# Transpose, copy and degree-count work of the adjacency build spread over the windows of the next tile, with new transpose groups and new limits for choosing the build path

A Trainium2 kernel in raw Bass, reviewed for correctness before it was run.

## The reference

~~~python
import numpy as np
import jax
import jax.numpy as jnp
def _softmax(x, axis=-1):
    return jax.nn.softmax(x, axis=axis)
def _gelu(x):
    return jax.nn.gelu(x, approximate=True)
def _silu(x):
    return jax.nn.silu(x)
def _sigmoid(x):
    return jax.nn.sigmoid(x)
def _layernorm(x, axis=-1, eps=1e-05):
    m = jnp.mean(x, axis=axis, keepdims=True)
    v = jnp.var(x, axis=axis, keepdims=True)
    return (x - m) / jnp.sqrt(v + eps)
def _scatter_add(tgt, idx, src, axis=0):
    return tgt.at[idx].add(src)
def _segment_sum(src, seg, n):
    return jax.ops.segment_sum(src, seg, n)
kernel_name = 'mk_gnn_resnorm_d2_gnn_r32_d7d7f8'
def setup_inputs(seed: int=0):
    np.random.seed(seed)
    _w = jnp.asarray
    def _rec_inputs():
        import jax
        import jax.numpy as jnp
        _gk = jax.random.key(seed)
        x = -0.0002117 + 1 * jax.random.normal(jax.random.fold_in(_gk, 1), (3125, 256), jnp.float32)
        src = jax.random.randint(jax.random.fold_in(_gk, 2), (50000,), 0, 3125, jnp.int32)
        dst = jax.random.randint(jax.random.fold_in(_gk, 3), (50000,), 0, 3125, jnp.int32)
        _o = jnp.argsort(dst, stable=True)
        src = src[_o]
        dst = dst[_o]
        return (x, src, dst)
    x, src, dst = _rec_inputs()
    def _L0_gnn_setup():
        import jax, jax.numpy as jnp
        import numpy as np
        N = 3125
        E = 100000
        IN_DIM = 256
        def _edge_vals(rows):
            deg = jnp.zeros((N,), dtype=jnp.float32).at[rows].add(1.0)
            deg = jnp.where(deg == 0, 1.0, deg)
            return 1.0 / deg[rows]
        def _layer(x, rows, cols, vals, W, b):
            neigh = jax.ops.segment_sum(vals[:, None] * x[cols], rows, num_segments=N)
            cat = jnp.concatenate([x, neigh], axis=1)
            return jax.nn.relu(cat @ W.T + b)
        key = jax.random.key(seed)
        k1, k2, k3, k4, k5 = jax.random.split(key, 5)
        features = jax.random.normal(k1, (N, IN_DIM), dtype=jnp.float32)
        rows = jax.random.randint(k2, (E,), 0, N, dtype=jnp.int64)
        cols = jax.random.randint(k3, (E,), 0, N, dtype=jnp.int64)
        s0 = 1.0 / np.sqrt(2 * IN_DIM)
        W0 = jax.random.normal(k4, (256, 2 * IN_DIM), dtype=jnp.float32) * s0
        b0 = jnp.zeros((256,), dtype=jnp.float32)
        s1 = 1.0 / np.sqrt(2 * 256)
        W1 = jax.random.normal(k5, (256, 2 * 256), dtype=jnp.float32) * s1
        b1 = jnp.zeros((256,), dtype=jnp.float32)
        return {'features': features, 'rows': rows, 'cols': cols, 'W0': W0, 'b0': b0, 'W1': W1, 'b1': b1}
    _L0_gnn_all = _L0_gnn_setup()
    _L0_gnn_in = {k: v for k, v in _L0_gnn_all.items() if k in ('W0', 'b0', 'W1', 'b1')}
    del _L0_gnn_all
    def _L1_gnn_setup():
        import jax, jax.numpy as jnp
        import numpy as np
        N = 3125
        E = 50000
        IN_FEATS = 256
        OUT_FEATS = 256
        MAXK = 32
        def _maxk(x, k):
            _, idx = jax.lax.top_k(x, k)
            rows = jnp.arange(x.shape[0])[:, None]
            mask = jnp.zeros_like(x).at[rows, idx].set(1.0)
            return x * mask
        key = jax.random.key(seed)
        k1, k2, k3, k4, k5 = jax.random.split(key, 5)
        feat = jax.random.normal(k1, (N, IN_FEATS), dtype=jnp.float32)
        W_self = jax.random.normal(k2, (IN_FEATS, OUT_FEATS), dtype=jnp.float32) * (1.0 / np.sqrt(IN_FEATS))
        W_neigh = jax.random.normal(k3, (IN_FEATS, OUT_FEATS), dtype=jnp.float32) * (1.0 / np.sqrt(IN_FEATS))
        src = jax.random.randint(k4, (E,), 0, N, dtype=jnp.int64)
        dst = jax.random.randint(k5, (E,), 0, N, dtype=jnp.int64)
        return {'feat': feat, 'W_self': W_self, 'W_neigh': W_neigh, 'src': src, 'dst': dst}
    _L1_gnn_all = _L1_gnn_setup()
    _L1_gnn_in = {k: v for k, v in _L1_gnn_all.items() if k in ('W_self', 'W_neigh')}
    del _L1_gnn_all
    return {'x': x, 'src': src, 'dst': dst, 'L0_gnn_W0': _L0_gnn_in['W0'], 'L0_gnn_b0': _L0_gnn_in['b0'], 'L0_gnn_W1': _L0_gnn_in['W1'], 'L0_gnn_b1': _L0_gnn_in['b1'], 'L1_gnn_W_self': _L1_gnn_in['W_self'], 'L1_gnn_W_neigh': _L1_gnn_in['W_neigh']}
def reference(x, src, dst, L0_gnn_W0, L0_gnn_b0, L0_gnn_W1, L0_gnn_b1, L1_gnn_W_self, L1_gnn_W_neigh):
    import jax
    import jax.numpy as jnp
    def _L0_gnn_ref(features, rows, cols, W0, b0, W1, b1):
        import jax, jax.numpy as jnp
        import numpy as np
        N = 3125
        E = 100000
        IN_DIM = 256
        def _edge_vals(rows):
            deg = jnp.zeros((N,), dtype=jnp.float32).at[rows].add(1.0)
            deg = jnp.where(deg == 0, 1.0, deg)
            return 1.0 / deg[rows]
        def _layer(x, rows, cols, vals, W, b):
            neigh = jax.ops.segment_sum(vals[:, None] * x[cols], rows, num_segments=N)
            cat = jnp.concatenate([x, neigh], axis=1)
            return jax.nn.relu(cat @ W.T + b)
        vals = _edge_vals(rows)
        x = _layer(features, rows, cols, vals, W0, b0)
        x = _layer(x, rows, cols, vals, W1, b1)
        return x
    def _L1_gnn_ref(feat, W_self, W_neigh, src, dst):
        import jax, jax.numpy as jnp
        import numpy as np
        N = 3125
        E = 50000
        IN_FEATS = 256
        OUT_FEATS = 256
        MAXK = 32
        def _maxk(x, k):
            _, idx = jax.lax.top_k(x, k)
            rows = jnp.arange(x.shape[0])[:, None]
            mask = jnp.zeros_like(x).at[rows, idx].set(1.0)
            return x * mask
        n = feat.shape[0]
        h_self = feat @ W_self
        h_neigh = feat @ W_neigh
        h_sparse = _maxk(h_neigh, MAXK)
        msg = h_sparse[src]
        summed = jax.ops.segment_sum(msg, dst, num_segments=n)
        deg = jax.ops.segment_sum(jnp.ones((src.shape[0],), dtype=feat.dtype), dst, num_segments=n)
        neigh = summed / jnp.maximum(deg, 1.0)[:, None]
        return h_self + neigh
    x = _layernorm(x + _L0_gnn_ref(x, src, dst, L0_gnn_W0, L0_gnn_b0, L0_gnn_W1, L0_gnn_b1), axis=-1)
    x = _layernorm(x + _L1_gnn_ref(x, L1_gnn_W_self, L1_gnn_W_neigh, src, dst), axis=-1)
    return x
_drawn_inputs = setup_inputs
def setup_inputs(seed=0):
    import zlib
    import numpy as np
    out = dict(_drawn_inputs(seed))
    spreads = {'L0_gnn_b0': (0.0, 0.1), 'L0_gnn_b1': (0.0, 0.1)}
    factors = {}
    for name, (base, spread) in spreads.items():
        noise = np.random.default_rng([zlib.crc32(name.encode()), seed]).standard_normal(out[name].shape)
        drawn = base * np.exp(spread * noise) if base else spread * noise
        out[name] = jnp.asarray(drawn.astype(out[name].dtype))
    for name, factor in factors.items():
        out[name] = (out[name] * factor).astype(out[name].dtype)
    return out
~~~

## The kernel before

This version passed the check below.

Parts that the change does not touch are left out, as marked.

~~~python
from contextlib import ExitStack
import concourse.bass as bass
from concourse import mybir
N, E, F = 3125, 50000, 256
P = 125
NT = N // P
CH = E // P
SLAB = N + 3
G = 4
W = 25
WT = P // W
NW = N // W
S = 4
J = S + 1
XC = [0, 9, 17, 25]
SHIFTS = [64, 32, 16]
PACK = 128
KEY = NT * W
B0W = 13
EQ, EG = 4, CH // 4
DQ = 4
DR = (NT + DQ - 1) // DQ
BT = 5
NB = NT // BT
H0, H1 = 313, 312
MAXK = 32
EPS = 1e-5
NEG = -3.0e38
ROUND = 12582912.0
TG = [7, 6, 6, 6]
TG0 = [0, 7, 13, 19]
F32, F16, I32 = mybir.dt.float32, mybir.dt.float16, mybir.dt.int32
ALU = mybir.AluOpType
ACT = mybir.ActivationFunctionType
X = mybir.AxisListType.X
ds = bass.ds
def gnn(nc, x, src, dst, w0, b0, w1, b1, wself, wneigh, out):
    ctx = ExitStack()
    with ctx:
        sem_names = set()
        def sem(name):
            assert name not in sem_names
            sem_names.add(name)
            return ctx.enter_context(nc.semaphore(name))
        class Arena:
            def __init__(self, at, end):
                self.at, self.end = at, end
            def __call__(self, name, shape, dt):
                size = 2 if dt == F16 else 4
                for n in shape[1:]:
                    size *= n
                t = nc.alloc_sbuf_tensor_at(name, shape, dt, offset=self.at)
                self.at += (size + 31) // 32 * 32
                assert self.at <= self.end, (name, self.at, self.end)
                return t
        keep = Arena((nc.sbuf_base + 31) // 32 * 32, nc.sbuf_usable_end)
        ct_at = keep.at
        ct = keep("ct", [P, NT, N], F16)
        xs = keep("xs", [P, NT, 2 * F], F16)
        identf = keep("identf", [128, 128], F32)
        ident16 = keep("ident16", [P, P], F16)
        sel8 = keep("sel8", [P, 9, 8], F16)
        scales = keep("scales", [128, 6], F32)
        rdeg_src = keep("rdeg_src", [P, DR * DQ], F32)
        rdeg_dst = keep("rdeg_dst", [P, NT], F32)
        deg_part = keep("deg_part", [P, NT, 4], F32)
        epsb = keep("epsb", [P, 1], F32)
        xs32 = xs[:, :, :].bitcast(F32)
        shared_at = keep.at
        bld = Arena(shared_at, nc.sbuf_usable_end)
        slab = [bld(f"slab{i}", [P, SLAB], F16) for i in range(2)]
        slab3 = [t[:, 0:N].rearrange("p (b d) -> p b d", d=P) for t in slab]
        src_hot2 = [bld(f"src_hot{i}", [128, S, 128], F16) for i in range(2)]
        key_hot2 = [bld(f"key_hot{i}", [128, S, KEY], F16) for i in range(2)]
# ... lines 75 to 155 left out
        c_dram = nc.dram_tensor("c_dram", (NT, P, N), F16).ap()
        wt_dram = nc.dram_tensor("wt_dram", (2, 128, 4 * F), F32).ap()
        h1_dram = nc.dram_tensor("h1_dram", (NT, P, F), F32).ap()
        parts_dram = [nc.dram_tensor(f"parts_dram{i}", (NT, P, 2 * F), F16).ap() for i in range(2)]
        z_dram = nc.dram_tensor("z_dram", (NT, P, F), F32).ap()
        x_t = x.rearrange("(t p) f -> t p f", p=P)
        out_t = out.rearrange("(t p) f -> t p f", p=P)
        bank = [ctx.enter_context(nc.psum_tensor(f"bank{i}", [128, 512], F32)) for i in range(8)]
        tr16 = [bank[4 + i][:, :].bitcast(F16).rearrange("p (k c) -> p k c", c=128) for i in range(2)]
        agg = [[bank[0], bank[1]], [bank[2], bank[3]]]
        tp = [bank[i][:, 0:2 * P].rearrange("p (c n) -> p c n", c=2) for i in (4, 7)]
# ... lines 167 to 180 left out
        slow_step, win_rows, bound_step = sem("slow_step"), sem("win_rows"), sem("bound_step")
        win_hot, win_done, deg_summed, deg_copied = sem("win_hot"), sem("win_done"), sem("deg_summed"), sem("deg_copied")
        hot_ready, jobs_done = sem("hot_ready"), sem("jobs_done")
        win_free, tr_done, tr_free = sem("win_free"), sem("tr_done"), sem("tr_free")
        slab_stored = [sem("slab_stored0"), sem("slab_stored1")]
        x_split, x_parts, stats3 = sem("x_split"), sem("x_parts"), sem("stats3")
# ... lines 187 to 218 left out
        def _(sp):
# ... lines 220 to 228 left out
            sp.dma_start(wt_dram.rearrange("l p f -> p l f"), w_t[:, :, :, :].rearrange("p l c f -> p l (c f)")
                         ).then_inc(wt_stored, 16)
            def store_slab(t, par):
                sp.wait_ge(win_free, WT * t + WT + 2)
                sp.dma_start(c_dram[ds(t, 1), :, :].rearrange("o p n -> (o p) n"),
                             slab[par][:, 0:N]).then_inc(slab_stored[par], 16)
            with sp.Fori(0, NT // 2) as m:
                t = m * 2
                store_slab(t, 0)
                store_slab(t + 1, 1)
            store_slab(NT - 1, 0)
            sp.wait_ge(tr_done, 4 * NT)
            sp.wait_ge(x_split, NT)
            sp.wait_ge(slab_stored[0], 16 * 13)
# ... lines 243 to 251 left out
            def store_h(n, i, parts):
# ... lines 253 to 257 left out
                sp.dma_start(h1_dram[ds(T, 1), :, :].rearrange("o p n -> (o p) n"), hb[b][:, :]
                             ).then_inc(h_stored[b], 16)
            with sp.Fori(0, NB - 1) as n:
                for i in range(3):
                    store_h(n, i, True)
# ... lines 263 to 284 left out
            for i in range(BT):
                store_h(NB - 1, i, False)
            sp.wait_ge(mm_done, BT * NB)
            sp.wait_ge(bank_read, BT * NB)
# ... lines 289 to 295 left out
            def load_c(c):
                sp.dma_start(ct[:, c * BT:(c + 1) * BT, :], c_dram[c * BT:(c + 1) * BT, :, :].rearrange("t p n -> p t n")
                             ).then_inc(c_loaded[(c + 1) // 2], 16)
            for n in range(NB):
# ... lines 300 to 327 left out
            def store_out(g, i):
                sp.wait_ge(o_ready, g * BT + i + 1)
                sp.dma_start(out_t[ds(g * BT + i, 1), :, :].rearrange("o p n -> (o p) n"), xy[0][:, i, :]
                             ).then_inc(o_stored[i], 16)
            with sp.Fori(0, NB - 1) as g:
                for i in range(BT):
                    store_out(g, i)
# ... lines 335 to 341 left out
        def _(pool):
# ... lines 343 to 355 left out
            nc.gpsimd.memset(identf[:, :], 0.0).then_inc(pool_step, 1)
            nc.gpsimd.memset(ident16[:, :], 0.0).then_inc(pool_step, 1)
            nc.gpsimd.memset(sel8[:, :, :], 0.0).then_inc(pool_step, 1)
            for i in range(2):
                nc.gpsimd.memset(slab[i][:, N:SLAB], 0.0).then_inc(const_ready, 1)
            nc.gpsimd.iota(chunk_no[:, :], [[EG, EQ]], base=0, channel_multiplier=1,
                           allow_small_or_imprecise_dtypes=True).then_inc(const_ready, 1)
# ... lines 363 to 375 left out
            nc.gpsimd.affine_select(out=sel8[:, :, :], in_=sel8[:, :, :], compare_op=ALU.not_equal, fill=1.0, base=0,
                                    pattern=[[1, 9], [-1, 8]], channel_multiplier=0).then_inc(const_ready, 1)
            for m, n in ((identf, 128), (ident16, P)):
                nc.gpsimd.affine_select(out=m[:, :], in_=m[:, :], compare_op=ALU.not_equal, fill=1.0, base=0,
                                        pattern=[[-1, n]], channel_multiplier=1).then_inc(const_ready, 1)
            pool.wait_ge(scale_ready, 1)
            with pool.Fori(0, NT) as t:
                step = 3 + 3 * t
                nc.gpsimd.tensor_tensor(xscaled[:, :], xs32[:, ds(t, 1), :].rearrange("p o f -> p (o f)"),
# ... lines 385 to 396 left out
        NCONST = 20
        @block.vector
        def _(dve):
# ... lines 400 to 526 left out
                step(v.tensor_copy(sv[:, :, :], bank[6][0:1, 0:16].rearrange("p (a b) -> p a b", a=2)))
                step(v.tensor_tensor(sw[:, 0:1], sv[:, 0, 1:2], sv[:, 0, 2:3], ALU.max))
                step(v.tensor_tensor(sw[:, 1:2], sv[:, 0, 3:4], sv[:, 0, 4:5], ALU.max))
                step(v.tensor_copy(sw[:, 4:5], sv[:, 0, 0:1]))
                step(v.tensor_tensor(sw[:, 2:3], sw[:, 4:5], sw[:, 0:1], ALU.mult))
                step(v.tensor_tensor(sw[:, 5:6], sw[:, 2:3], sw[:, 1:2], ALU.add))
                step(v.tensor_tensor(sw[:, 3:4], sv[:, 1, 5:6], sv[:, 1, 6:7], ALU.add))
                step(v.tensor_scalar(sw[:, 6:7], sw[:, 3:4], 1.01 * F ** 0.5, None, ALU.mult))
                step(v.tensor_scalar(sw[:, 8:11], sw[:, 4:7], 1e-20, None, ALU.max))
                step(v.tensor_scalar(svi[:, 0:3], sw[:, 8:11].bitcast(I32), 0x7F800000, None, ALU.bitwise_and))
                step(v.tensor_scalar(sbits[:, 0:3], svi[:, 0:3], -1.0, float(268 << 23), ALU.mult, ALU.add))
                step(v.tensor_copy(srow[:, 0:3], sbits[:, 0:3].bitcast(F32)))
                v.tensor_scalar(srow[:, 3:6], svi[:, 0:3].bitcast(F32), 2.0 ** -14, None, ALU.mult).then_inc(scale_row, 1)
            def scales_out():
                dve.wait_ge(scale_psum, 1)
                v.tensor_copy(scales[:, :], bank[6][:, 16:22]).then_inc(scale_ready, 1)
            def quick_hots(w, b):
                dve.wait_ge(win_done, w + 1)
                v.tensor_tensor(src_hot2[b][:, :, :],
                                iota16[:, 0:128].rearrange("p (o a) -> p o a", o=1).broadcast_to([128, S, 128]),
                                job_src[:, :, ds(w, 1)].broadcast_to([128, S, 128]), ALU.is_equal)
                for s in range(S):
                    last = v.tensor_scalar(key_hot2[b][:, s, :], iota16[:, :],
                                           job_key[:, s, ds(w, 1)], None, ALU.is_equal)
                last.then_inc(win_hot, 1)
            def general_hots(w):
                first = dve.value_load(table[0:1, 0, ds(w, 1)], min_val=0, max_val=CH)
                g0 = dve.value_load(table[0:1, 1, ds(w, 1)], min_val=0, max_val=NW * CH)
                g1 = dve.value_load(table[0:1, 1, ds(w + 1, 1)], min_val=0, max_val=NW * CH)
                off = woff[:, ds(w, 1)]
                with dve.Fori(g0, g1) as j:
                    chunk = nc.s_assert_within((j - g0) * G + first, 0, CH,
                                               skip_runtime_bounds_check_because="groups cover whole chunks up to the padding")
                    for k in range(G):
                        dve.wait_ge(jobs_done, j * G + k + 1)
                        v.tensor_scalar(src_hot[k][:, 0:P], iota16[0:P, 0:P], srcp_t[:, ds(chunk + k, 1)], None,
                                        ALU.is_equal)
                        v.tensor_scalar(key_hot[k][:, :], iota16[0:P, :], off, key_t[:, ds(chunk + k, 1)], ALU.add,
                                        ALU.is_equal).then_inc(hot_ready, 1)
            dve.wait_ge(matched_ready, 1)
            dve.wait_ge(cols_copied, 2)
            total = dve.value_load(matched[0:1, 0:1], min_val=0, max_val=E)
            with dve.If(total > E + 5):
                quick_hots(0, 0)
                bound_parts()
                quick_hots(1, 1)
                bound_rows()
                quick_hots(2, 0)
                bounds()
                quick_hots(3, 1)
                scales_out()
                quick_hots(4, 0)
                with dve.Fori(0, (NW - WT) // 4) as m:
                    for j in range(4):
                        quick_hots(m * 4 + (WT + j), (WT + j) % 2)
            with dve.If(total < E + 5):
                general_table()
                bound_parts()
                bound_rows()
                bounds()
                scales_out()
                with dve.Fori(0, NW) as w:
                    general_hots(w)
            dve.wait_ge(tr_free, 4 * NT + 2)
            step(v.tensor_reduce(rdeg_dst[:, :], deg_part[:, :, :], X, ALU.add))
            step(v.tensor_scalar(rdeg_dst[:, :], rdeg_dst[:, :], 1.0, None, ALU.max))
            step(v.reciprocal(rdeg_dst[:, :], rdeg_dst[:, :]))
            step(v.tensor_scalar(rdeg_dst[:, :], rdeg_dst[:, :], scales[0:P, 5:6], None, ALU.mult))
            dve.wait_ge(deg_summed, 1)
            v.tensor_copy(deg_rows[:, :], bank[7][0:8, 0:DQ * P]).then_inc(deg_copied, 1)
            dve.wait_ge(deg_done, 1)
            v.tensor_scalar(rdeg_src[:, :].rearrange("p (j q) -> p j q", q=DQ),
                                 bank[7][0:P, 0:DQ * 8].rearrange("p (q j) -> p j q", j=8)[:, 0:DR, :], 1.0, None, ALU.max).then_inc(deg_read, 1)
            dve.wait_ge(deg_read, 1)
            step(v.reciprocal(rdeg_src[:, :], rdeg_src[:, :]))
            def affine(T, Q, i, base, reads=None):
                reads = T if reads is None else reads
                ps = dense[i % 2]
                dve.wait_ge(mm_done, Q + 1)
                v.scalar_tensor_tensor(t1[:, :], ps[0:P, 0:F], 1.0, bias_sb[:, :], ALU.mult, ALU.add
                                       ).then_inc(dve_step, 1)
                dve.wait_ge(dve_step, base + 1)
                v.scalar_tensor_tensor(t2[i % 2][:, :], ps[0:P, F:2 * F], rdeg_src[:, ds(T, 1)], t1[:, :],
                                       ALU.mult, ALU.add).then_inc(bank_read, 1)
                dve.wait_ge(bank_read, reads + 1)
            def low_part1(T, i, out):
                dve.wait_ge(relu_ready, T + 1)
                v.scalar_tensor_tensor(out[:, F:2 * F], hb[i % 2][:, :], scales[0:P, 1:2],
                                       out[:, 0:F], ALU.mult, ALU.subtract).then_inc(lo_ready, 1)
            dve.wait_ge(wts_loaded[0], 32)
            base0 = done[0]
            def block1(n, out):
                for i in range(BT):
                    T = n * BT + i
                    affine(T, T, i, base0 + T)
                    if i:
                        low_part1(T - 1, i - 1, out(T - 1, i - 1))
                low_part1(n * BT + BT - 1, BT - 1, out(n * BT + BT - 1, BT - 1))
            with dve.Fori(0, NB - 1) as n:
                block1(n, lambda T, i: part[i % 2])
            block1(NB - 1, lambda T, i: xs[:, T, :])
# ... lines 628 to 702 left out
            with dve.Fori(0, NB) as g:
                for i in range(BT):
                    T = g * BT + i
# ... lines 706 to 724 left out
                                    ALU.subtract, ALU.mult).then_inc(o_ready, 1)
                    dve.wait_ge(o_ready, T + 1)
                    dve.sem_inc(n3_read, 1)
        @block.scalar
        def _(act):
            a = nc.scalar
            act.sem_inc(win_free, 2)
            act.sem_inc(tr_free, 2)
            act.wait_ge(picked, 1)
            a.activation(row[0][:, 0:S * P], bank[1][0:P, 0:S * P], ACT.Copy).then_inc(row_copied, 1)
            a.activation(row[0][:, S * P:J * P], bank[2][0:P, 0:P], ACT.Copy).then_inc(row_copied, 1)
            act.wait_ge(cols_t, 2)
            a.activation(job_src[:, :, :].rearrange("p s w -> p (s w)"), bank[4][:, 0:S * NW], ACT.Copy
                         ).then_inc(cols_copied, 1)
            act.wait_ge(w_loaded, 32)
            act.wait_ge(const_ready, NCONST)
            for h in range(2):
                a.activation(junk[:, :], w_nat[:, 0, h, :], ACT.Abs, accum_out=stat[:, 1 + h:2 + h]
                             ).then_inc(act_step, 1)
                act.wait_ge(act_step, h + 1)
            act.sem_inc(act_sums, 1)
            for l in range(2):
                for h in range(2):
                    act.wait_ge(wt_psum, 2 * l + h + 1)
                    b = bank[6 + h]
                    a.activation(w_t[:, l, :, h * 128:(h + 1) * 128],
                                 b[:, :].rearrange("p (c o) -> p c o", c=4), ACT.Copy).then_inc(wt_copied, 1)
            def win_copy(t, par, u, quick):
                w = t * WT + u
                if quick:
                    act.wait_ge(win_done, w + 3)
                else:
                    g1 = act.value_load(table[0:1, 1, ds(w + 1, 1)], min_val=0, max_val=NW * CH)
                    act.wait_ge(jobs_done, g1 * G + G)
                if u == 0:
                    act.wait_ge(slab_stored[par], t * 8 if par == 0 else (t - 1) * 8)
                q = (par + u) % 2
                out0 = slab3[par][:, 0:B0W, u * W:(u + 1) * W]
                out1 = slab3[par][:, B0W:NT, u * W:(u + 1) * W]
                a.activation(out0, bank[2 * q][0:P, 0:B0W * W].rearrange("p (b d) -> p b d", d=W), ACT.Copy)
                a.activation(out1, bank[2 * q + 1][0:P, 0:(NT - B0W) * W].rearrange("p (b d) -> p b d", d=W),
                             ACT.Copy).then_inc(win_free, 1)
            def tr_copy(t):
                for g in range(4):
                    act.wait_ge(tr_done, 4 * t + g + 1)
                    a.activation(ct[:, ds(t, 1), TG0[g] * P:(TG0[g] + TG[g]) * P].rearrange("p o (b s) -> p (o b) s", s=P),
                                 tr16[g % 2][0:P, 0:TG[g], 0:P], ACT.Copy,
                                 accum_out=deg_part[:, ds(t, 1), g:g + 1].rearrange("p o g -> p (o g)")
                                 ).then_inc(tr_free, 1)
            def copies(quick):
                for u in range(WT):
                    win_copy(0, 0, u, quick)
                act.wait_ge(wt_stored, 16)
                act.wait_ge(scale_ready, 1)
                with act.Fori(0, NT // 2) as m:
                    t = m * 2 + 1
                    for par, tt in ((1, t), (0, t + 1)):
                        win_copy(tt, par, 0, quick)
                        tr_copy(tt - 1)
                        for u in range(1, WT):
                            win_copy(tt, par, u, quick)
            act.wait_ge(matched_ready, 1)
            total = act.value_load(matched[0:1, 0:1], min_val=0, max_val=E)
            with act.If(total > E + 5):
                copies(True)
            with act.If(total < E + 5):
                act.wait_ge(table_ready, 1)
                copies(False)
            tr_copy(NT - 1)
            act.wait_ge(tr_done, 4 * NT)
            act.wait_ge(slab_stored[0], 16 * 13)
            act.wait_ge(slab_stored[1], 16 * 12)
            act.wait_ge(x_split, NT)
            def tr_out(Q, i):
                act.wait_ge(tp_done, Q + 1)
                act.wait_ge(mm_done, free_at(Q, i))
                a.activation(tr_sb[i % 2][:, :, :], tp[i % 2], ACT.Copy).then_inc(tp_copied, 1)
            def agg_copy(k, l, Q0):
                act.wait_ge(agg_done, k + 1)
                for h, (lo, wd) in enumerate(((0, H0), (H0, H1))):
                    for f in range(2):
                        last = a.activation(nt_sb[:, f, lo:lo + wd], agg[f][h][:, 0:wd], ACT.Copy,
                                            scale=scales[:, 3 + l:4 + l])
                        if f or h:
                            last.then_inc(agg_copied, 1)
                        if h == 0:
                            tr_out(Q0 + f, f)
            def block1(n, out, parts_out):
                Q0 = n * BT
                agg_copy(n, 0, Q0)
                for i in range(BT):
                    if i + 2 < BT:
                        tr_out(Q0 + i + 2, i + 2)
                    b, T = i % 2, n * BT + i
                    act.wait_ge(bank_read, T + 1)
                    if parts_out:
                        act.wait_ge(part_stored[b], (n * uses(i) + c0(i)) * 16)
                    act.wait_ge(h_stored[b], (n * uses(i) + c0(i)) * 16)
                    a.activation(hb[b][:, :], t2[b][:, :], ACT.Relu)
                    a.activation(out(T, i)[:, 0:F], t2[b][:, :], ACT.Relu, scale=scales[0:P, 1:2]
                                 ).then_inc(relu_ready, 1)
            with act.Fori(0, NB - 1) as n:
                block1(n, lambda T, i: part[i % 2], True)
            block1(NB - 1, lambda T, i: xs[:, T, :], False)
            def root(n, i):
                b, T = i % 2, n * BT + i
                act.wait_ge(var_ready, T + 1)
                a.activation(sd[b][:, 0:1], mv[b][:, 1:2], ACT.Sqrt, bias=epsb[:, :]).then_inc(sd_ready, 1)
            def high(n, i):
                b, T = i % 2, n * BT + i
                act.wait_ge(sparse_ready, T + 1)
                if n < NB - 1:
                    act.wait_ge(sp_stored[b], 16 * (uses(i) * n + c0(i)))
                out = part[b] if n < NB - 1 else xs[:, T, :]
                a.activation(out[:, 0:F], sparse[b][:, :], ACT.Copy, scale=scales[0:P, 2:3]).then_inc(sphi_ready, 1)
            act.wait_ge(part_stored[0], 16 * 3 * (NB - 1))
            act.wait_ge(part_stored[1], 16 * 2 * (NB - 1))
            for n in range(NB):
                Q0 = q_b(n)
                agg_copy(NB + n, 1, Q0)
                for s in range(2 * BT):
# ... lines 846 to 849 left out
                    if s >= BT:
# ... lines 851 to 853 left out
                        ps = dense[s % 2]
                        a.activation(xy[n % 2][:, i, :], ps[0:P, 0:F], ACT.Copy).then_inc(z_ready, 1)
                        if n:
                            act.wait_ge(sparse_ready, (n - 1) * BT + i + 1)
                        a.activation(hn[i][:, :], ps[0:P, F:2 * F], ACT.Copy).then_inc(c_read, 1)
                for i in range(BT):
                    high(n, i)
            with act.Fori(0, NB) as g:
                for i in range(BT):
                    act.wait_ge(var3, g * BT + i + 1)
                    a.activation(sd[i % 2][:, 0:1], mv[i % 2][:, 1:2], ACT.Sqrt, bias=epsb[:, :]).then_inc(sd3, 1)
        @block.tensor
        def _(pe):
            mm = nc.tensor.matmul
            pe.wait_ge(before_ready, 1)
            for g in range(EQ):
# ... lines 870 to 878 left out
            def weights_t(l, h):
                for c in range(4):
                    last = nc.tensor.transpose(bank[6 + h][:, c * 128:(c + 1) * 128],
                                               w_nat[:, l, h, c * 128:(c + 1) * 128], identf[:, :])
                last.then_inc(wt_psum, 1)
            weights_t(0, 0)
            weights_t(0, 1)
            for j, (m, b) in enumerate(((row_col, bank[3]), (row_src, bank[4]))):
                pe.wait_ge(cols_ready, j + 1)
                for k in range(S):
                    last = nc.tensor.transpose(b[:, k * NW:(k + 1) * NW], m[:, k * 128:(k + 1) * 128], identf[0:P, 0:P])
                last.then_inc(cols_t, 1)
            pe.wait_ge(count_ready, 1)
# ... lines 892 to 896 left out
            def general_table():
                for j, (m, b) in enumerate(((srcp, bank[0]), (key, bank[1]))):
                    for g in range(EQ):
                        last = nc.tensor.transpose(b[0:P, g * EG:(g + 1) * EG], m[:, g, :], identf[0:EG, 0:EG])
                last.then_inc(keys_t, 1)
                pe.wait_ge(diag_ready, 1)
# ... lines 903 to 911 left out
            def bounds_t():
                pe.wait_ge(stat_ready, 6)
                pe.wait_ge(act_sums, 1)
                pe.wait_ge(wt_copied, 4)
                nc.tensor.transpose(bank[6][0:8, 0:128], stat[:, :], identf[:, :]).then_inc(stat_psum, 1)
            def bounds_row():
                pe.wait_ge(stat_red, 2)
                mm(bank[6][0:1, 0:8], stat_r[:, 0:1], identf[0:8, 0:8], start=True, stop=True)
                mm(bank[6][0:1, 8:16], stat_r[:, 1:2], identf[0:8, 0:8], start=True, stop=True).then_inc(stat_row, 1)
            def scales_b():
                pe.wait_ge(scale_row, 1)
                mm(bank[6][:, 16:22], onesf[:, :], srow[:, :], start=True, stop=True).then_inc(scale_psum, 1)
            def first_degrees():
                mm(bank[7][0:8, 0:DQ * P], sel8[:, 8, :], iota16[0:P, 0:DQ * P], start=True, stop=False,
                   skip_group_check=True)
            pe.wait_ge(matched_ready, 1)
            pe.wait_ge(cols_copied, 2)
            pe.sem_inc(jobs_done, G)
            pe.sem_inc(win_done, 2)
            def job(q, k, start, stop):
                pe_kw = dict(start=start, stop=stop, skip_group_check=True)
                mm(bank[2 * q][0:P, 0:B0W * W], src_hot[k][:, 0:P], key_hot[k][:, 0:B0W * W], **pe_kw)
                mm(bank[2 * q + 1][0:P, 0:(NT - B0W) * W], src_hot[k][:, 0:P], key_hot[k][:, B0W * W:KEY], **pe_kw
                   ).then_inc(jobs_done, 1)
            def quick_window(t, par, u):
                w = t * WT + u
                q = b = (par + u) % 2
                pe.wait_ge(win_hot, w + 1)
                pe.wait_ge(win_free, w + 1)
                for s in range(S):
                    kw = dict(start=s == 0, stop=s == S - 1, skip_group_check=True)
                    mm(bank[2 * q][:, 0:B0W * W], src_hot2[b][:, s, :], key_hot2[b][:, s, 0:B0W * W], **kw)
                    last = mm(bank[2 * q + 1][:, 0:(NT - B0W) * W], src_hot2[b][:, s, :],
                              key_hot2[b][:, s, B0W * W:KEY], **kw)
                last.then_inc(win_done, 1)
            def window(t, par, u):
                w = t * WT + u
                q = (par + u) % 2
                g0 = pe.value_load(table[0:1, 1, ds(w, 1)], min_val=0, max_val=NW * CH)
                g1 = pe.value_load(table[0:1, 1, ds(w + 1, 1)], min_val=0, max_val=NW * CH)
                pe.wait_ge(win_free, w + 1)
                for k in range(G):
                    pe.wait_ge(hot_ready, g0 * G + k + 1)
                    job(q, k, k == 0, False)
                with pe.If(g0 + 1 < g1):
                    with pe.Fori(g0 + 1, g1) as j:
                        for k in range(G):
                            pe.wait_ge(hot_ready, j * G + k + 1)
                            job(q, k, False, False)
            def transposes(t, par):
                pe.wait_ge(win_free, WT * t + WT + 2)
                for g in range(4):
                    pe.wait_ge(tr_free, 4 * t + g + 1)
                    for i in range(TG[g]):
                        last = nc.tensor.transpose(tr16[g % 2][:, i, 0:P],
                                                   slab[par][:, (TG0[g] + i) * P:(TG0[g] + i) * P + 128], ident16[:, :])
                    last.then_inc(tr_done, 1)
            def degree_sums(t, end=False):
                pe.wait_ge(tr_free, 4 * t + 6)
                for j in range(DR):
                    wd = min(DQ, NT - DQ * j) * P
                    rhs = ct[:, ds(t, 1), j * DQ * P:j * DQ * P + wd].rearrange("p o f -> p (o f)")
                    last = mm(bank[7][0:8, 0:wd], sel8[:, j, :], rhs, start=False, stop=end and j == DR - 1,
                              skip_group_check=True)
                return last
            def windows(one_window, between=()):
                for u in range(WT):
                    one_window(0, 0, u)
                    for action in between[u:u + 1]:
                        action()
                first_degrees()
                with pe.Fori(0, NT // 2) as m:
                    t = m * 2 + 1
                    for par, tt in ((1, t), (0, t + 1)):
                        one_window(tt, par, 0)
                        transposes(tt - 1, 1 - par)
                        for u in range(1, WT):
                            one_window(tt, par, u)
                            if u == 2:
                                degree_sums(tt - 1)
            total = pe.value_load(matched[0:1, 0:1], min_val=0, max_val=E)
            with pe.If(total > E + 5):
                def weights_and_bounds():
                    more_weights_t()
                    bounds_t()
                windows(quick_window, (weights_and_bounds, bounds_row, scales_b))
            with pe.If(total < E + 5):
                general_table()
                more_weights_t()
                bounds_t()
                bounds_row()
                scales_b()
                windows(window)
            transposes(NT - 1, 0)
            degree_sums(NT - 1, True).then_inc(deg_summed, 1)
            pe.wait_ge(deg_copied, 1)
            for g in range(DQ):
                last = nc.tensor.transpose(bank[7][0:P, g * 8:(g + 1) * 8], deg_rows[:, g * P:(g + 1) * P],
                                           identf[0:8, 0:8])
            last.then_inc(deg_done, 1)
            pe.wait_ge(deg_read, 1)
            pe.wait_ge(x_split, NT)
            def aggregate(k, n, parts=None):
                pe.wait_ge(agg_copied, 3 * k)
                def one(t, start, stop):
                    for h, (lo, wd) in enumerate(((0, H0), (H0, H1))):
                        for f in range(2):
                            for p in range(2):
                                if isinstance(t, int):
                                    lhs = xs[:, t, p * F + f * 128:p * F + f * 128 + 128]
                                    rhs = ct[:, t, ds(n * BT * P + lo, wd)]
                                else:
                                    lhs = xs[:, ds(t, 1), p * F + f * 128:p * F + f * 128 + 128].rearrange("p o f -> p (o f)")
                                    rhs = ct[:, ds(t, 1), ds(n * BT * P + lo, wd)].rearrange("p o f -> p (o f)")
                                last = mm(agg[f][h][:, 0:wd], lhs, rhs, start=start and p == 0, stop=stop and p == 1,
                                          skip_group_check=True)
                    return last
                if parts is None:
                    one(0, True, False)
                    with pe.Fori(1, NT - 1) as t:
                        one(t, False, False)
                else:
                    for c in range(NB):
                        if c < NB - 1:
                            pe.wait_ge(parts[c], 16)
                        else:
                            pe.wait_ge(lo_ready, NT)
                        if c == 0:
                            one(0, True, False)
                        with pe.Fori(max(1, c * BT), min(NT - 1, (c + 1) * BT)) as t:
                            one(t, False, False)
                one(NT - 1, False, True).then_inc(agg_done, 1)
            def transpose_tile(Q, i, tile):
                pe.wait_ge(tp_copied, free_at(Q, i))
                for c in range(2):
                    last = nc.tensor.transpose(tp[i % 2][:, c, :], tile[:, c * 128:(c + 1) * 128], identf[0:P, 0:P])
                last.then_inc(tp_done, 1)
            def product_b(Q, i, k):
# ... lines 1050 to 1059 left out
            def block1(n):
# ... lines 1061 to 1066 left out
                for i in range(BT):
                    pe.wait_ge(bank_read, free_at(Q0 + i, i))
                    product_b(Q0 + i, i, n)
                    if i + 2 < BT:
                        transpose_tile(Q0 + i + 2, i + 2, selfb[:, i + 2, :])
            with pe.Fori(0, NB) as n:
                block1(n)
            for n in range(NB):
# ... lines 1075 to 1107 left out
            def tile3(T, i, b0_, b1_):
                for b in range(b0_, b1_):
                    if b < NT - 1:
                        out, lhs = bank[i][:, :], ct[:, ds(T, 1), b * P:b * P + 128]
                    else:
                        out, lhs = bank[i][0:P, :], ct[:, ds(T, 1), b * P:(b + 1) * P]
                    last = mm(out, lhs.rearrange("p o d -> p (o d)"), xs[:, b, :], start=b == 0, stop=b == NT - 1,
                              skip_group_check=True)
# ... lines 1116 to 1124 left out
            for g0, g1, s in ((1, 3, c_loaded[1]), (3, NB, c_loaded[2])):
                pe.wait_ge(s, 32)
                with pe.Fori(g0, g1) as g:
                    for i in range(BT):
                        T = g * BT + i
                        pe.wait_ge(n3_read, T + 1 - BT)
                        tile3(T, i, 0, NT).then_inc(n3_done, 1)
_INS = ["x", "src", "dst", "L0_gnn_W0", "L0_gnn_b0", "L0_gnn_W1", "L0_gnn_b1", "L1_gnn_W_self", "L1_gnn_W_neigh"]
def kernel(**inputs):
# ... lines 1134 to 1136 left out
    from concourse.bass_utils import run_bass_kernel_spmd as _run
    nc = _bacc.Bacc("TRN2", target_bir_lowering=False, num_devices=1, dynamic_dma_scratch_size=1024)
    arrays, args = {}, []
    for name in _INS:
        a = _np.ascontiguousarray(inputs[name])
        arrays[f"in_{name}_dram"] = a
        args.append(nc.dram_tensor(f"in_{name}_dram", a.shape, _mybir.dt.from_np(a.dtype), kind="ExternalInput").ap())
    out = nc.dram_tensor("out_dram", (N, F), _mybir.dt.float32, kind="ExternalOutput").ap()
# ... lines 1145 to 1148 left out
~~~

## The change

While the adjacency counts of one destination tile are built window by window, the previous tile's slab is transposed into `ct` and its source degrees are summed. The change spreads that work over the windows, with one of the four groups of transposes and copies after each of the first four windows, so that TensorE and ScalarE alternate instead of stalling on a block of all four groups. The groups become 8, 4, 8 and 5 blocks, so each ends on a boundary of the 500-column degree sums, and `DG` lists which sums each group completes. The path test returns to the real condition: the packed quick path runs when every edge was matched, the general path otherwise.

~~~diff
--- before.py
+++ after.py
@@ -26,10 +26,11 @@
 MAXK = 32
 EPS = 1e-5
 NEG = -3.0e38
 ROUND = 12582912.0
-TG = [7, 6, 6, 6]
-TG0 = [0, 7, 13, 19]
+TG = [8, 4, 8, 5]
+TG0 = [0, 8, 12, 20]
+DG = [(0, 2), (2, 3), (3, 5), (5, 7)]
 F32, F16, I32 = mybir.dt.float32, mybir.dt.float16, mybir.dt.int32
 ALU = mybir.AluOpType
 ACT = mybir.ActivationFunctionType
 X = mybir.AxisListType.X
@@ -565,9 +566,9 @@
                                         ALU.is_equal).then_inc(hot_ready, 1)
             dve.wait_ge(matched_ready, 1)
             dve.wait_ge(cols_copied, 2)
             total = dve.value_load(matched[0:1, 0:1], min_val=0, max_val=E)
-            with dve.If(total > E + 5):
+            with dve.If(total > E - 1):
                 quick_hots(0, 0)
                 bound_parts()
                 quick_hots(1, 1)
                 bound_rows()
@@ -578,9 +579,9 @@
                 quick_hots(4, 0)
                 with dve.Fori(0, (NW - WT) // 4) as m:
                     for j in range(4):
                         quick_hots(m * 4 + (WT + j), (WT + j) % 2)
-            with dve.If(total < E + 5):
+            with dve.If(total < E):
                 general_table()
                 bound_parts()
                 bound_rows()
                 bounds()
@@ -763,35 +764,35 @@
                 out1 = slab3[par][:, B0W:NT, u * W:(u + 1) * W]
                 a.activation(out0, bank[2 * q][0:P, 0:B0W * W].rearrange("p (b d) -> p b d", d=W), ACT.Copy)
                 a.activation(out1, bank[2 * q + 1][0:P, 0:(NT - B0W) * W].rearrange("p (b d) -> p b d", d=W),
                              ACT.Copy).then_inc(win_free, 1)
-            def tr_copy(t):
-                for g in range(4):
-                    act.wait_ge(tr_done, 4 * t + g + 1)
-                    a.activation(ct[:, ds(t, 1), TG0[g] * P:(TG0[g] + TG[g]) * P].rearrange("p o (b s) -> p (o b) s", s=P),
-                                 tr16[g % 2][0:P, 0:TG[g], 0:P], ACT.Copy,
-                                 accum_out=deg_part[:, ds(t, 1), g:g + 1].rearrange("p o g -> p (o g)")
-                                 ).then_inc(tr_free, 1)
+            def tr_copy(t, g):
+                act.wait_ge(tr_done, 4 * t + g + 1)
+                a.activation(ct[:, ds(t, 1), TG0[g] * P:(TG0[g] + TG[g]) * P].rearrange("p o (b s) -> p (o b) s", s=P),
+                             tr16[g % 2][0:P, 0:TG[g], 0:P], ACT.Copy,
+                             accum_out=deg_part[:, ds(t, 1), g:g + 1].rearrange("p o g -> p (o g)")
+                             ).then_inc(tr_free, 1)
             def copies(quick):
                 for u in range(WT):
                     win_copy(0, 0, u, quick)
                 act.wait_ge(wt_stored, 16)
                 act.wait_ge(scale_ready, 1)
                 with act.Fori(0, NT // 2) as m:
                     t = m * 2 + 1
                     for par, tt in ((1, t), (0, t + 1)):
-                        win_copy(tt, par, 0, quick)
-                        tr_copy(tt - 1)
-                        for u in range(1, WT):
+                        for u in range(WT):
                             win_copy(tt, par, u, quick)
+                            if u < 4:
+                                tr_copy(tt - 1, u)
             act.wait_ge(matched_ready, 1)
             total = act.value_load(matched[0:1, 0:1], min_val=0, max_val=E)
-            with act.If(total > E + 5):
+            with act.If(total > E - 1):
                 copies(True)
-            with act.If(total < E + 5):
+            with act.If(total < E):
                 act.wait_ge(table_ready, 1)
                 copies(False)
-            tr_copy(NT - 1)
+            for g in range(4):
+                tr_copy(NT - 1, g)
             act.wait_ge(tr_done, 4 * NT)
             act.wait_ge(slab_stored[0], 16 * 13)
             act.wait_ge(slab_stored[1], 16 * 12)
             act.wait_ge(x_split, NT)
@@ -957,19 +958,18 @@
                     with pe.Fori(g0 + 1, g1) as j:
                         for k in range(G):
                             pe.wait_ge(hot_ready, j * G + k + 1)
                             job(q, k, False, False)
-            def transposes(t, par):
+            def transposes(t, par, g):
                 pe.wait_ge(win_free, WT * t + WT + 2)
-                for g in range(4):
-                    pe.wait_ge(tr_free, 4 * t + g + 1)
-                    for i in range(TG[g]):
-                        last = nc.tensor.transpose(tr16[g % 2][:, i, 0:P],
-                                                   slab[par][:, (TG0[g] + i) * P:(TG0[g] + i) * P + 128], ident16[:, :])
-                    last.then_inc(tr_done, 1)
-            def degree_sums(t, end=False):
-                pe.wait_ge(tr_free, 4 * t + 6)
-                for j in range(DR):
+                pe.wait_ge(tr_free, 4 * t + g + 1)
+                for i in range(TG[g]):
+                    last = nc.tensor.transpose(tr16[g % 2][:, i, 0:P],
+                                               slab[par][:, (TG0[g] + i) * P:(TG0[g] + i) * P + 128], ident16[:, :])
+                last.then_inc(tr_done, 1)
+            def degree_sums(t, g, end=False):
+                pe.wait_ge(tr_free, 4 * t + g + 3)
+                for j in range(*DG[g]):
                     wd = min(DQ, NT - DQ * j) * P
                     rhs = ct[:, ds(t, 1), j * DQ * P:j * DQ * P + wd].rearrange("p o f -> p (o f)")
                     last = mm(bank[7][0:8, 0:wd], sel8[:, j, :], rhs, start=False, stop=end and j == DR - 1,
                               skip_group_check=True)
@@ -982,29 +982,32 @@
                 first_degrees()
                 with pe.Fori(0, NT // 2) as m:
                     t = m * 2 + 1
                     for par, tt in ((1, t), (0, t + 1)):
-                        one_window(tt, par, 0)
-                        transposes(tt - 1, 1 - par)
-                        for u in range(1, WT):
+                        for u in range(WT):
                             one_window(tt, par, u)
-                            if u == 2:
-                                degree_sums(tt - 1)
+                            if u < 4:
+                                transposes(tt - 1, 1 - par, u)
+                            if u:
+                                degree_sums(tt - 1, u - 1)
             total = pe.value_load(matched[0:1, 0:1], min_val=0, max_val=E)
-            with pe.If(total > E + 5):
+            with pe.If(total > E - 1):
                 def weights_and_bounds():
                     more_weights_t()
                     bounds_t()
                 windows(quick_window, (weights_and_bounds, bounds_row, scales_b))
-            with pe.If(total < E + 5):
+            with pe.If(total < E):
                 general_table()
                 more_weights_t()
                 bounds_t()
                 bounds_row()
                 scales_b()
                 windows(window)
-            transposes(NT - 1, 0)
-            degree_sums(NT - 1, True).then_inc(deg_summed, 1)
+            for g in range(4):
+                transposes(NT - 1, 0, g)
+            for g in range(4):
+                last = degree_sums(NT - 1, g, g == 3)
+            last.then_inc(deg_summed, 1)
             pe.wait_ge(deg_copied, 1)
             for g in range(DQ):
                 last = nc.tensor.transpose(bank[7][0:P, g * 8:(g + 1) * 8], deg_rows[:, g * P:(g + 1) * P],
                                            identf[0:8, 0:8])
~~~

## The check

The check is the build for the chip, then a run in the instruction-level simulator with its race detector on. The run must end, and the outputs must be finite and agree with the reference within bounds. The ways it can end:

A. it passes
B. a data race: two accesses to the same memory (SBUF, PSUM or DRAM) that nothing orders, a PSUM bank conflict among them
C. a semaphore race: a wait that different increments can meet, or an increment or clear that is not ordered with a wait and can change what the wait sees
D. deadlock or hang: instructions wait on each other for ever, whether the build finds the cycle, the simulator stops, or the run times out
E. NaN or inf turns up in an output or on the way
F. wrong values: finite, but they differ from the reference by more than the check allows
G. a read of memory that was never written or still holds another tile's data, or an access out of bounds
H. the build refuses the kernel: no space, an operand or instruction that the hardware rules do not allow, or a check of the builder such as low-precision accumulation
I. the chip stops the program with an error

## The review, before the run

**Groups and shapes.** `TG = [8, 4, 8, 5]` sums to 25 and `TG0 = [0, 8, 12, 20]` gives its prefix sums. `tr16` views a 2 KiB bank as 1024 fp16, so it has eight slots of 128 and eight blocks fit exactly. The last slot ends at element 1020, and the zero that pairs with the odd 125th element (the Trainium skill, PSUM page) falls at 1021, inside the bank. ACT reads only `[0:P, 0:TG[g], 0:P]`, all of it written. The last slab read is columns 3000 to 3128, which is `SLAB`.

**Degree sums.** Sum `j` reads blocks 4j to 4j+3. Groups end at blocks 8, 12, 20 and 25. `DG` assigns j = 0–1, 2, 3–4 and 5–6, so no sum reads a block of a later group. All seven are covered once, and j = 6 has width 125. Bank 7 is opened by `first_degrees()` before the loop, and the rest use `start=False`. The final `stop` is still on j = 6.

**`tr_free`.** It starts at 2 and gains 1 per copy.
- `transposes` waits for 4t+g+1, so copies up to index 4t+g-2 are done and the same bank is free.
- `degree_sums` waits for 4t+g+3, so copy (t, g) itself is done.
- The last wait is 96+3+3 = 102, which is 4·25+2.

**`win_free` and slabs.** Each group waits for 5t+7, meaning all five windows of tile t are copied. Transposes of tile tt-1 now run until u = 3 of tile tt, while ACT fills the other slab. ACT reaches `win_copy(tt + 1, ...)` only after `tr_copy(tt-1, 3)`, which waits for `tr_done` of the last group. The slab is therefore not overwritten under TensorE. `slab_stored` still covers the store DMA.

**Deadlock, trip by trip.** PE order is win0, tr0, win1, tr1, deg0, win2, tr2, deg1, win3, tr3, deg2, win4, deg3. ACT order is wc0, tc0, wc1, tc1, wc2, tc2, wc3, tc3, wc4.
- win2 needs wc0, and tr2 needs tc0.
- deg0 needs tc0, deg1 needs tc1 after wc1, and deg3 needs tc3 after wc3.
- tr0 needs wc4 of the previous tile.

Each need is produced from work PE issued earlier, so there is no cycle. The tail is also sound: tr2 of tile 24 needs copy 0, which needs only tr0.

**`ct` over early buffers.** ACT still passes `wt_stored` and `scale_ready` before its first `tr_copy`. No copy moves ahead of the window copy that preceded it before, so reuse of that region is no less ordered.

**The path switch.** With `max_val=E`, the old `total > E + 5` never held, so the passing run exercised only the general path. Now `total > E - 1` and `total < E` are complementary on every engine. Windows average 400 edges with a deviation near 20 against 512 slots, so the quick path probably runs. This deserves the least trust, because the preceding pass does not cover it.
- `win_done` starts at 2. Hots for w wait for w+1, so window w-2 has released the buffer. The copy waits for w+3, so window w is done.
- q, b and w share one parity. DVE covers 5 + 30·4 = 125 windows.
- Startup interleaves: `bounds_t` follows window 0, `bounds_row` window 1 and `scales_b` window 2. DVE places `bound_parts`, `bound_rows` and `bounds` after hots 0, 1 and 2. Neither side waits on something behind its own wait.
- Bank 7 holds weight transposes first. `wt_copied` at 4 is awaited in `bounds_t`, before `first_degrees()`.
- The packing into `job_src` and `job_key` is out of view. A short match count falls back to the general path.

**Numerics.** Counts are small integers, exact in fp16 and in fp32 sums. Regrouping `deg_part` changes nothing after the reduction.

**Build.** The waits add about one distinct expression per tile, so register pressure barely moves.

Chances: A 86%, B 4%, C 1%, D 3%, E 1%, F 3%, G 1%, H 1%, I 0%.

Forecast: A

## The result

The version passed the check.

## Why

**The new schedule ran whichever path was taken.** `windows(quick_window, ...)` and `windows(window)` share one loop body, and `copies(True)` and `copies(False)` share the ScalarE order. The passing run therefore covers the spread transposes, copies and degree sums.

**No cycle between TensorE and ScalarE.** Within a tile, TensorE issues window u, then group u, then degree sums u-1. ScalarE issues window copy u, then group copy u. `degree_sums(tt - 1, u - 1)` waits for copy u-1, which waits for group u-1 and stands behind window copy u-1 on ScalarE. The TensorE work that both depend on stands earlier in TensorE's order.

**Transposed groups in two banks.** `pe.wait_ge(tr_free, 4 * t + g + 1)`, with `act.sem_inc(tr_free, 2)` at the start, means copies up to index 4t+g-2 are done. That index is the last user of the same `tr16` bank. Eight fp16 slots of 128 fill 2048 bytes, one bank exactly; a ninth would have left it.

**Degree sums read only copied blocks.** `pe.wait_ge(tr_free, 4 * t + g + 3)` means copy 4t+g is done. Groups end at blocks 8, 12, 20 and 25, and the sums in `DG` end at 8, 12, 20 and 25. With the old `TG = [7, 6, 6, 6]`, sum 1 would have read block 7 after a wait that covered only blocks 0 to 6. A wait of 4t+g+2 would have let the sums run one copy early.

**Bank 7 accumulates across other work.** `first_degrees()` opens 500 columns with `start=True` and the zero selector `sel8[:, 8, :]`, and every later sum uses `start=False`. In between, windows write banks 0 to 3 and transposes write banks 4 and 5. A starting matmul clears bits only in its own bank, by the Trainium skill's "PSUM — Partial Sum Buffer", so the open sum survives the finer interleaving.

**Slab reuse.** Groups of tile tt-1 now read their slab until window 3 of tile tt. ScalarE writes that slab again at the first window copy of tile tt+1, after `tr_copy(tt - 1, u)` with u = 3 has waited for `tr_done` of the last group. Moving that copy past the first window copy of tile tt+1 would have stopped both engines: that window copy waits for a window that TensorE issues after `degree_sums(tt - 1, 3)`, which waits for the moved copy.

**Tail counts.** `tr_free` ends at 2 + 100 = 102, which meets both the last degree wait (96 + 3 + 3) and `4 * NT + 2` on VectorE. `win_free`, and on the quick path `win_done`, end at 127, the largest value waited for in `transposes` and in the quick path's `win_copy`.

**The path test.** DVE, ACT and PE all changed to `total > E - 1` and `total < E`, which are complementary for integers. Had one engine kept the old limit, a total of E would have sent it down the general path while another took the quick one. If DVE were the one, PE would then wait on `win_hot`, which in the code shown only `quick_hots` raises.

**What stays open.** The loads declare `max_val=E`, so `total > E + 5` could not hold before and the earlier pass covers only the general path. No run states the value of `matched`. If it is E, this pass covers the quick path, and the general path with the new schedule is not run; if it is lower, the quick path is not run. The code that packs `job_src` and `job_key` is left out.

## On a chip

No chip run is shown, so whether the finer alternation saves time is open. The code puts one increment on the last matmul of a quick window and one on the last transpose of each group, and the Trainium skill's "TensorE: Matmul & The Clock Gate" supports this by stating that matmuls start and complete in program order.

## The review in hindsight

The forecast was right. The deciding step was writing out both orders, "win0, tr0, win1, tr1, deg0, ..." against "wc0, tc0, wc1, tc1, ...", and showing that each need is produced by work TensorE issued earlier. The index counts on `tr_free`, with its start value of 2, closed the bank reuse and the reads of `ct`.

Matching `DG` against the group ends also mattered, since the finer waits are sound only if no sum reads past the end of the group whose copy it waits for.

One place stayed an estimate: "so the quick path probably runs". The 400 edges against 512 slots rest on an even spread over windows, and the criterion for a match is in code left out above. The pass does not confirm it. The review marked this as its least trusted place and checked the quick path's counts, which was the right response.

It did not spell out why window matmuls with `start=True` between the degree sums leave bank 7's open accumulation alone. That is a small gap, because those windows write other banks.

## What to carry to other kernels

When a block of work is split into groups interleaved with other work, write out each engine's new order and check that every wait is met by something issued earlier. Then convert each threshold, with the semaphore's start value, into the index of the last finished item, and compare it with the last item actually read. When a branch limit changes, check that every engine that branches uses the same limit, and ask which path an earlier pass really covered.
